# A change to a kernel

A Trainium2 kernel in raw Bass. Each change is traced through the code before it is run; then its result is given, and at the end why.

## The inputs

From the reference program:

~~~python
kernel_name = 'mk_cond_resid_d4_seqx_r4_f68d38'
~~~

The reference program's inputs, by name, type and shape:

~~~text
x: float32 [32, 256, 256]
itok_Sx32_0_1023: int32 [256, 32]
condB_uprev: float32 [32]
condB_tauraws: float32 [32]
cond_256: float32 [32, 64]
condB_bn2: float32 [32]
cond_1024: float32 [32, 256]
itok_B_0_7: int32 [32]
fside_BxSxS_0: float32 [32, 256, 256]
itok_B_0_5: int32 [32]
mask_SxS_bk0: bool [256, 256]
mask_Sx32_bk1: bool [256, 32]
L0_cond_Wq: float32 [256, 256]
L0_cond_bq: float32 [256]
L0_cond_Wk: float32 [256, 256]
L0_cond_bk: float32 [256]
L0_cond_Wv: float32 [256, 256]
L0_cond_bv: float32 [256]
L0_cond_Wo: float32 [256, 256]
L0_cond_bo: float32 [256]
L1_cond_tau_ctx: float32 []
L1_cond_Wg: float32 [256, 512]
L1_cond_bg: float32 [256]
L1_cond_Wn1: float32 [64, 256]
L1_cond_bn1: float32 [64]
L1_cond_Wsoma: float32 [256, 256]
L1_cond_bsoma: float32 [256]
L1_cond_Wtemp: float32 [256, 256]
L1_cond_btemp: float32 [256]
L1_cond_Wout: float32 [256, 256]
L1_cond_gamma: float32 [256]
L1_cond_beta: float32 [256]
L2_cond_W1: float32 [256, 1024]
L2_cond_b1: float32 [1024]
L2_cond_W2: float32 [1024, 192]
L2_cond_b2: float32 [192]
L2_cond_We: float32 [8, 1024, 64]
L2_cond_be: float32 [8, 64]
L3_cond_braak_embed: float32 [6, 256]
~~~

## The kernel

This version passes the check below. Parts that the changes do not touch are left out, as marked.

~~~python
from contextlib import contextmanager, ExitStack
import concourse.bass as bass
from concourse import mybir
F32 = mybir.dt.float32
F32R = mybir.dt.float32r
BF16 = mybir.dt.bfloat16
I32 = mybir.dt.int32
U8 = mybir.dt.uint8
ALU = mybir.AluOpType
ACT = mybir.ActivationFunctionType
AX = mybir.AxisListType
P = 128
S = 256
D = 256
C = D // P
# ... lines 16 to 22 left out
def at_least(eng, sem, value):
    if isinstance(value, int) and value <= 0:
        return
    eng.wait_ge(sem, value)
def landed(n, par):
    return 8 * (n - par) + 16
@contextmanager
def pairs(eng, first, end):
    with eng.Fori(0, (end - first) // 2) as i:
        yield i * 2 + first
def attention_layer(nc, sem_ctx, ctx, t, X, NB, consts):
    def sb(name, shape, dt):
        return ctx.enter_context(nc.sbuf_tensor("a_" + name, shape, dt))
    def ps(name, shape, dt=F32):
        return ctx.enter_context(nc.psum_tensor("a_" + name, shape, dt))
# ... lines 38 to 48 stand in the diff
    st = [sb(f"st{i}", [P, 2, 4, C, S], F32R) for i in range(2)]
    v_pad = [sb(f"v_pad{i}", [P, C, HEADS, 32], F32) for i in range(2)]
    e_all = sb("e", [P, E_BUFS, 4, S], F32)
    e = [e_all[:, i] for i in range(E_BUFS)]
# ... lines 53 to 58 stand in the diff
    att = [sb(f"att{i}", [P, C, S], F32) for i in range(2)]
# ... lines 60 to 82 left out
    bank = ps("bank", [P, C, S])
    d_const, d_idx, d_mask, d_w = (sem(n) for n in ("d_const", "d_idx", "d_mask", "d_w"))
# ... lines 85 to 91 stand in the diff
    d_stack = [[sem(f"d_stack{half}{par}") for par in range(2)] for half in range(2)]
    d_max, mt_done, mrow_done = ([sem(f"{n}{half}") for half in range(2)] for n in ("d_max", "mt", "mrow"))
    s_done, red_done = sem("s_done"), sem("red_done")
    t_done, exp_done, p_done, pv_done = sem("t_done"), sem("exp_done"), sem("p_done"), sem("pv_done")
    raw_done, rden_done = sem("raw"), sem("rden")
    d_row, d_den, d_r, d_rep, d_merge = (sem(n) for n in ("d_row", "d_den", "d_r", "d_rep", "d_merge"))
    att_done, wo_done, x1_done, delta_done = (sem(n) for n in ("att", "wo", "x1", "delta"))
# ... lines 99 to 114 stand in the diff
    def members(g):
# ... lines 116 to 119 left out
    def _(sp):
# ... lines 121 to 124 left out
        sp.dma_start(halves[:], t["halves"]).then_inc(d_const, 16)
# ... lines 126 to 135 stand in the diff
            sp.wait_ge(stack_free[half], n + 1)
            for done, count, term, first, step in ((hi_done, n + 1, 0, 1, 1), (lo_done, 2 * n + 1, 1, 1, 2), (lo_done, 2 * n + 2, 2, 0, 2)):
                sp.wait_ge(done, count)
                for j in (2 * half, 2 * half + 1):
                    sp.dma_start(st[par][term::4, :, j].bitcast(F32), split[par][j::4, first:first + step + 1:step].bitcast(F32))\
                      .then_inc(d_stack[half][par], 16)
# ... lines 142 to 155 stand in the diff
            place_max(n, par, 1)
            at_least(sp, d_x, n * 16)
# ... lines 158 to 170 stand in the diff
            with pairs(sp, 2, NB - 4) as n:
# ... lines 172 to 178 left out
    def _(pool):
# ... lines 180 to 203 left out
        def low_part(n, par, i):
            if i == 0:
                pool.wait_ge(hi_done, n + 1)
                if not (isinstance(n, int) and n < 2):
                    for half in d_stack:
                        pool.wait_ge(half[par], STACK_DMAS * landed(n - 2, par))
            kind, lo, hi = ((1, 3, 2), (0, 0, 1))[i]
            pool.tensor_tensor(split[par][:, lo], full[:, kind], split[par][:, hi].bitcast(F32), ALU.subtract).then_inc(lo_done, 1)
        def residual(n):
            pool.wait_ge(delta_done, n + 1)
            pool.wait_ge(d_x, 16 * (n + 1))
            xo = X[:, :, n * S:n * S + S] if isinstance(n, int) else X[:, :, bass.ds(n * S, S)]
            pool.tensor_tensor(xo, delta[:], xo, ALU.add).then_inc(x1_done, 1)
        def denominators(n, par, half):
# ... lines 218 to 221 left out
            pool.dma_start(den_rows[:, half], raw_v[par][half][1 - half::32].rearrange("j c s -> j (c s)")).then_inc(d_row, 16)
# ... lines 223 to 227 left out
        def merge(n, par):
            pool.dma_start(raw_v[par][0][1::2], raw_v[par][1][1::2]).then_inc(d_merge, 16)
# ... lines 230 to 234 left out
        def spread(n):
            pool.wait_ge(d_r, 16 * (n + 1))
            at_least(pool, att_done, n)
            pool.sem_inc(pool_seen, 1)
# ... lines 239 to 247 stand in the diff
            if finish:
                denominators(n - 1, 1 - par, 0)
            if maxi:
                after_weigh(n, 2)
                weights(n + 1, 1 - par)
            if finish:
                denominators(n - 1, 1 - par, 1)
            if proj:
                after_weigh(n, 3)
                low_part(n + 2, par, 0)
            if finish:
                compact(n - 1)
            if proj:
                after_weigh(n, 4)
# ... lines 262 to 276 stand in the diff
        masks(1, 1)
        weights(0, 0)
        batches(pool, body)
        for half in range(2):
# ... lines 281 to 290 left out
    def _(dve):
# ... lines 292 to 338 left out
        def weigh(n, par, g):
            kc = g % 2
            dve.wait_ge(exp_done, 2 * (n * GROUPS + g + 1))
# ... lines 342 to 351 left out
        def normalize(n, par):
            dve.wait_ge(d_rep, 32 * (n + 1))
            dve.wait_ge(d_merge, 16 * (n + 1))
# ... lines 355 to 361 stand in the diff
                if g > 0:
                    weigh(n, par, g - 1)
                elif finish:
                    weigh(n - 1, 1 - par, GROUPS - 1)
                if g == 4 and not (isinstance(n, int) and n < 2):
                    normalize(n - 2, par)
                if g == 6 and finish:
                    reciprocal(n - 1)
# ... lines 370 to 377 left out
    def _(act):
        act.wait_ge(d_const, 16 * CONST_LOADS)
        act.activation(lam[:], u_all[:], ACT.Exp, scale=-5.0).then_inc(lam_exp, 1)
        act.wait_ge(d_w, 16 * 8)
# ... lines 382 to 387 stand in the diff
            for c in range(C):
                act.activation(full[:, 0, c], bank[:, c], ACT.Identity, bias=bq[:, c:c + 1]).then_inc(qf_done, 1)
        def whole_k(n):
            act.wait_ge(proj_k, n + 1)
# ... lines 392 to 395 left out
        def high_parts(n, par):
            if not (isinstance(n, int) and n < 2):
                for half in d_stack:
                    act.wait_ge(half[par], STACK_DMAS * landed(n - 2, par))
            act.wait_ge(qf_done, C * (n + 1))
            act.wait_ge(kf_done, n + 1)
            act.activation(split[par][:, 1:3], full[:], ACT.Copy).then_inc(hi_done, 1)
# ... lines 403 to 408 left out
        def values(n, par):
            act.wait_ge(proj_v, n + 1)
# ... lines 411 to 417 left out
        def exps(n, g):
            if not (isinstance(n, int) and n == 0 and g < E_BUFS):
                act.wait_ge(pv_done, n * GROUPS + g - E_BUFS + 1)
            for r in range(2):
                act.wait_ge(t_done, 2 * (n * GROUPS + g) + r + 1)
                act.activation(e[g % E_BUFS][:, 2 * r:2 * r + 2], ps_t[r][:], ACT.Exp).then_inc(exp_done, 1)
        def max_rows(n, par, half):
# ... lines 425 to 427 left out
            act.activation(max_row[half][:], bank[0:HEADS // 2, 0], ACT.Copy).then_inc(mrow_done[half], 1)
        def raw(n, par, half):
# ... lines 430 to 432 left out
            act.activation(raw_v[par][half][:], ps_v[:], ACT.Copy).then_inc(raw_done, 1)
        def weight_parts(n, par):
            act.wait_ge(mixn_done, n + 1)
# ... lines 436 to 442 stand in the diff
                if g == 2 and finish:
                    raw(n - 1, 1 - par, 1)
                if g == 6:
                    raw(n, par, 0)
                exps(n, g)
                if g == 5 and maxi:
                    max_rows(n + 1, 1 - par, 0)
                if g == 0 and maxi:
                    weight_parts(n + 1, 1 - par)
                if proj:
                    if g == 0:
                        whole_q(n + 2)
                    elif g == 1:
# ... lines 456 to 463 stand in the diff
        act.activation(decay[:], lam[:], ACT.Exp, scale=-1.0).then_inc(lam_exp, 1)
# ... lines 465 to 469 left out
        for n in range(2):
# ... lines 471 to 480 stand in the diff
        batches(act, body)
        raw(NB - 1, 1, 1)
        projected(NB - 2)
        projected(NB - 1)
# ... lines 485 to 513 stand in the diff
            for j in range(K_SPARSE):
# ... lines 515 to 522 left out
        def score_rows(n, par, g):
# ... lines 524 to 526 left out
            if g % 4 == 0:
                pe.wait_ge(d_stack[half][par], STACK_DMAS * landed(n, par))
# ... lines 529 to 541 left out
        def score_cols(n, par, g):
# ... lines 543 to 545 left out
            if not (isinstance(n, int) and n == 0 and g == 0):
                pe.wait_ge(exp_done, 2 * (n * GROUPS + g))
# ... lines 548 to 554 left out
        def mix_values(n, par, g):
            half, cc, _, kc = members(g)
            pe.wait_ge(p_done, n * GROUPS + g + 1)
            if g == 0:
                pe.wait_ge(v_done, n + 1)
                at_least(pe, raw_done, 2 * n)
            if g == 4:
                pe.wait_ge(raw_done, 2 * n + 1)
            for j in range(4):
                ins = pe.matmul(ps_v[32 * j:32 * j + 32, cc], v_pad[par][:, kc, 4 * (2 * cc + half) + j], e[g % E_BUFS][:, j],
                                start=(g % 4 == 0), stop=(g % 4 == 3), tile_position=(0, 32 * j), skip_group_check=True)
                if j == 2 and g % 4 == 1:
                    ins.then_inc(stack_free[g // 4], 1)
            ins.then_inc(pv_done, 1)
# ... lines 569 to 582 left out
        def project_out(n, par, m):
# ... lines 584 to 591 left out
            for k in range(C):
# ... lines 593 to 599 stand in the diff
                score_cols(n, par, g)
                if g == 0:
                    turn_max(n, 1)
                if g == 5 and maxi:
# ... lines 604 to 611 stand in the diff
                    mix_values(n, par, g - 2)
                elif finish:
                    mix_values(n - 1, 1 - par, GROUPS + g - 2)
                if g == 0 and proj:
                    project_q(n + 2, par)
        pe.wait_ge(d_const, 16 * CONST_LOADS)
        pe.wait_ge(d_w, 16 * 8)
        for m in range(C):
            for k in range(C):
# ... lines 621 to 628 stand in the diff
        project_v(0, 0, 0)
        project_v(0, 0, 1)
        count(1)
# ... lines 632 to 644 left out
TRACES = 32
# ... lines 646 to 650 left out
def trace_layer(nc, sem_ctx, ctx, t, X, NB, consts):
    def sb(name, shape, dt=F32):
        return ctx.enter_context(nc.sbuf_tensor("b_" + name, shape, dt))
    def ps(name, shape, dt=F32):
        return ctx.enter_context(nc.psum_tensor("b_" + name, shape, dt))
    def sem(name):
        return sem_ctx.enter_context(nc.semaphore("b_" + name))
# ... lines 658 to 663 left out
    parts = lambda n, shape: (sb(n + "_hi", shape, F32R), sb(n + "_lo", shape, F32R))
# ... lines 665 to 717 left out
    scaled = wsoma
    pA = ps("pA", [P, C, S])
    pB = ps("pB", [P, 2, S])
    pS = [ps(f"pS{i}", [P, 2, D]) for i in range(2)]
# ... lines 722 to 724 left out
    d_tab, w_hi, w_lo, ones_done = sem("d_tab"), sem("w_hi"), sem("w_lo"), sem("ones")
    xhi_done, xlo_done, chi_done, clo_done, temphi_done, templo_done, mixhi_done, mixlo_done = (
        sem(n) for n in ("xhi", "xlo", "chi", "clo", "temphi", "templo", "mixhi", "mixlo"))
    d_in, v_step, a_set, a_bl, pe_set, set_done = (sem(n) for n in ("d_in", "v_step", "a_set", "a_bl", "pe_set", "set_done"))
# ... lines 729 to 736 left out
        sem(n) for n in ("out_mm", "sq", "std", "rstd", "normed", "back", "scaled", "x2"))
# ... lines 738 to 770 left out
        for i, (w, (hi, lo)) in enumerate(((wn1, wn1_p), (wg, wg_p), (wsoma, wsoma_p), (wtemp, wtemp_p))):
# ... lines 772 to 791 left out
        def body(n, par, has_a, has_c, has_x):
            if has_a:
                low_x(n + 1, 1 - par)
            if has_a:
                decays(n + 1, 1 - par)
            if has_c:
                residual(n - 1)
            if has_x:
                low_context(n + 2)
# ... lines 801 to 809 left out
    def _(dve):
# ... lines 811 to 858 left out
        low = slice(2 * TRACES, 3 * TRACES)
# ... lines 860 to 870 left out
        def modulation(n, par):
# ... lines 872 to 875 left out
            low = slice(TRACES, 2 * TRACES)
# ... lines 877 to 970 left out
        for w, (hi, lo) in ((wn1, wn1_p), (wg, wg_p), (wsoma, wsoma_p), (wtemp, wtemp_p)):
# ... lines 972 to 1058 left out
        def body(n, par, has_a, has_c, has_x):
            if has_a:
                high_x(n + 1, 1 - par)
            if has_c:
                high_temporal(n - 1)
                somas(n - 1)
                output_gate(n - 1)
            if has_a:
                hidden(n + 1)
            if has_c:
                high_mixed(n - 1)
            if has_a:
                mod_rows(n + 1)
                mod_cols(n + 1)
            if has_c:
                deviation(n - 1)
                normalized(n - 1)
            if has_a:
                input_gate(n + 1)
            spread_out(n)
            if has_c:
                scaling(n - 1)
            if has_x:
                high_context(n + 2)
            if has_a:
                turned(n + 1, 1 - par)
# ... lines 1085 to 1101 left out
    def _(pe):
# ... lines 1103 to 1107 left out
        def product(out, w_parts, x_parts, ks, m, width=P, first=True, last=True):
            terms = [(w, x, kw, kx) for kw, kx in ks for w, x in
                     ((w_parts[0], x_parts[0]), (w_parts[1], x_parts[0]), (w_parts[0], x_parts[1]))]
            for i, (w, x, kw, kx) in enumerate(terms):
                ins = pe.matmul(out, w[:, kw, m * P:m * P + width], x[:, kx],
                                start=(first and i == 0), stop=(last and i == len(terms) - 1))
            return ins
# ... lines 1115 to 1190 left out
        def output(n):
            pe.wait_ge(mixlo_done, n + 1)
            for m in range(C):
                ins = product(pZ[:, m], mixed_p, wout_p, [(k, k) for k in range(C)], m)
            ins.then_inc(out_mm, 1)
# ... lines 1196 to 1245 left out
        pe.wait_ge(w_lo, 4)
# ... lines 1247 to 1252 left out
HC = HIDDEN // P
ROUNDS = HC // 2
SHARED = 192
EXPERTS = 8
STAGES = 6
def expert_and_final(nc, sem_ctx, ctx, t, X, NB, consts):
    def sb(name, shape, dt=F32):
        return ctx.enter_context(nc.sbuf_tensor("c_" + name, shape, dt))
    def ps(name, shape, dt=F32):
        return ctx.enter_context(nc.psum_tensor("c_" + name, shape, dt))
    def sem(name):
        return sem_ctx.enter_context(nc.semaphore("c_" + name))
# ... lines 1265 to 1267 left out
    b1 = sb("b1", [P, HC])
    w2 = sb("w2", [P, HC, SHARED])
    w2a_hi, w2a_lo = sb("w2a_hi", [P, HC, P], F32R), sb("w2a_lo", [P, HC, P], F32R)
    w2b_hi = [sb(f"w2b_hi{i}", [P, HC, P], F32R) for i in range(2)]
    w2b_lo = [sb(f"w2b_lo{i}", [P, HC, P], F32R) for i in range(2)]
    we = [sb(f"we{i}", [P, HC, D - SHARED]) for i in range(2)]
# ... lines 1274 to 1278 left out
    key_t = [sb(f"key_t{i}", [P, C, S]) for i in range(2)]
    value = [sb(f"value{i}", [P, C, D]) for i in range(2)]
    x_hi = [sb(f"x_hi{i}", [P, C, S], F32R) for i in range(2)]
    x_lo = [sb(f"x_lo{i}", [P, C, S], F32R) for i in range(2)]
# ... lines 1283 to 1305 stand in the diff
    def batch_of(src, n):
# ... lines 1307 to 1314 stand in the diff
        if NB > 4:
            with pairs(eng, 2, NB - 2) as n:
# ... lines 1317 to 1319 left out
        body(NB - 1, 1, False, False, True)
# ... lines 1321 to 1327 stand in the diff
        for i in range(2):
            sp.dma_start(b2[i][:, 0:1], t["b2"][0:P]).then_inc(d_in, 16)
            sp.dma_start(b2[i][0:SHARED - P, 1:2], t["b2"][P:SHARED]).then_inc(d_in, 16)
        sp.dma_start(embed_all[:], t["embed"].partition_broadcast(P)).then_inc(d_in, 16)
        sp.wait_ge(d_in, 16 * LOADS)
        def load(n, par):
            at = slice(n, n + 1) if isinstance(n, int) else bass.ds(n, 1)
# ... lines 1335 to 1341 stand in the diff
            sp.dma_start(b2[par][SHARED - P:P, 1:2], t["be"][bass.ds(expert, 1)].rearrange("o p f -> p (o f)")).then_inc(d_bias[par], 16)
            if not (isinstance(n, int) and n < 2):
# ... lines 1344 to 1355 stand in the diff
        def body(n, par, ahead, splits, has_3):
            if ahead:
                load(n + 1, 1 - par)
# ... lines 1359 to 1361 left out
    def _(pool):
        def store(n, par):
            pool.wait_ge(y_done, n + 1)
            dst = batch_of(t["out"], n)
# ... lines 1366 to 1381 stand in the diff
    @block.vector
    def _(dve):
        def low_x(n, par):
            dve.wait_ge(xhi_done, n + 1)
            at = slice(n * S, n * S + S) if isinstance(n, int) else bass.ds(n * S, S)
            dve.tensor_tensor(x_lo[par][:], X[:, :, at], x_hi[par][:].bitcast(F32), ALU.subtract).then_inc(xlo_done, 1)
        def split(n, r):
            dve.wait_ge(gelu_done, ROUNDS * n + r + 1)
            if not (isinstance(n, int) and n == 0):
                dve.wait_ge(out_mm, ROUNDS * n + r - (ROUNDS - 1))
            dve.tensor_copy(hid_hi[r][:], hid[r % 2][:]).then_inc(hhi_done, 1)
            dve.wait_ge(hhi_done, ROUNDS * n + r + 1)
            dve.tensor_tensor(hid_lo[r][:], hid[r % 2][:], hid_hi[r][:].bitcast(F32), ALU.subtract).then_inc(hlo_done, 1)
        def residual(n, par):
            dve.wait_ge(out_mm, ROUNDS * (n + 1))
            dve.wait_ge(d_bias[par], landed(n, par))
# ... lines 1398 to 1400 left out
            ins.then_inc(x3_done, 1)
# ... lines 1402 to 1411 stand in the diff
        def normalize(n):
            dve.wait_ge(exp_done, n + 1)
# ... lines 1414 to 1418 left out
        def final(n, par):
            dve.wait_ge(v_mm, n + 1)
            if not (isinstance(n, int) and n < 2):
                dve.wait_ge(stored[par], landed(n - 2, par))
            at = slice(n * S, n * S + S) if isinstance(n, int) else bass.ds(n * S, S)
# ... lines 1424 to 1445 stand in the diff
        low_x(1, 1)
        dve.wait_ge(w_hi, 2)
        dve.tensor_tensor(w2a_lo[:], w2[:, :, 0:P], w2a_hi[:].bitcast(F32), ALU.subtract)
        for i in range(2):
            ins = dve.tensor_tensor(w2b_lo[i][:, :, 0:SHARED - P], w2[:, :, P:SHARED],
                                    w2b_hi[i][:, :, 0:SHARED - P].bitcast(F32), ALU.subtract)
        ins.then_inc(w_lo, 1)
        dve.wait_ge(d_in, 16 * LOADS)
# ... lines 1454 to 1461 stand in the diff
        def high_x(n, par):
            if not (isinstance(n, int) and n < 2):
                act.wait_ge(hid_mm, ROUNDS * (n - 1))
            at = slice(n * S, n * S + S) if isinstance(n, int) else bass.ds(n * S, S)
            act.activation(x_hi[par][:], X[:, :, at], ACT.Copy).then_inc(xhi_done, 1)
        def expert_high(n, par):
# ... lines 1468 to 1474 stand in the diff
                act.wait_ge(hlo_done, ROUNDS * n + r - 1)
            for i in range(2):
                ins = act.activation(hid[r % 2][:, i], pH[r][:, i], ACT.Gelu, bias=b1[:, 2 * r + i:2 * r + i + 1])
            ins.then_inc(gelu_done, 1)
        def exps(n):
# ... lines 1480 to 1482 left out
            for k in range(C):
                ins = act.activation(prob[:, k], pS[:, k], ACT.Exp, bias=neg_max[:, k:k + 1], accum_out=row_sum[:, k:k + 1])
            ins.then_inc(exp_done, 1)
# ... lines 1486 to 1506 stand in the diff
        act.activation(w1_hi[:], w1[:], ACT.Copy).then_inc(w_hi, 1)
        high_x(1, 1)
        act.wait_ge(d_w2, 16)
        act.activation(w2a_hi[:], w2[:, :, 0:P], ACT.Copy)
# ... lines 1511 to 1521 stand in the diff
    def _(pe):
        pe.wait_ge(w_lo, 1)
        def hidden(n, par, r):
            if r == 0:
                pe.wait_ge(xlo_done, n + 1)
            if not (isinstance(n, int) and n == 0):
                pe.wait_ge(gelu_done, ROUNDS * n + r - (ROUNDS - 1))
            terms = [(w, x, k) for k in range(C) for w, x in ((w1_hi, x_hi), (w1_lo, x_hi), (w1_hi, x_lo))]
# ... lines 1530 to 1534 left out
            ins.then_inc(hid_mm, 1)
# ... lines 1536 to 1542 stand in the diff
                for half, (hi, lo) in enumerate(((w2a_hi, w2a_lo), (w2b_hi[par], w2b_lo[par]))):
                    for term, (w, h) in enumerate(((hi, hid_hi[r]), (lo, hid_hi[r]), (hi, hid_lo[r]))):
# ... lines 1545 to 1596 stand in the diff
def build_program(nc, t):
    NB = t["xT"].shape[0]
# ... lines 1599 to 1609 left out
    before = np.concatenate([STEP * np.arange(CHUNKS)[None] - 1 - p[:, None],
                             STEP * np.arange(LATE, CHUNKS)[None] - 1 - P - p[:, None]], 1)
# ... lines 1612 to 1669 left out
~~~

## The check

Each version is built for the chip and then run in the instruction-level simulator with its race detector on. The run must end, and the outputs must be finite and agree with the reference within bounds. A version can fail by a data race, a semaphore race, a deadlock, NaN or inf, wrong values, a read of memory that it has not written, or a refusal by the build. The simulator fills memory that was never written with NaN and refuses most reads of bytes that still belong to an earlier tile.

## Change 1, to the kernel above

~~~diff
--- before.py
+++ after.py
@@ -38,11 +38,15 @@
     def sem(name):
         return sem_ctx.enter_context(nc.semaphore("a_" + name))
     ident, ident_bf, iota_bf = consts["ident"], consts["ident_bf"], consts["iota_bf"]
-    wq, wk, wv, wo = (sb(n, [P, C, D], F32) for n in ("wq", "wk", "wv", "wo"))
+    wq_lo, wk_lo, wv_lo = (sb(n + "_lo", [P, C, D], F32R) for n in ("wq", "wk", "wv"))
+    wq_hi, wk_hi, wv_hi = (sb(n + "_hi", [P, C, D], F32R) for n in ("wq", "wk", "wv"))
+    wo = sb("wo", [P, C, D], F32)
     bias = sb("bias", [P, 4, C], F32)
     bq = sb("bq", [P, C], F32)
     bo_all = sb("bo_all", [P, C], F32)
-    xs = [sb(f"xs{i}", [P, C, S], F32) for i in range(2)]
+    xs = sb("xs", [P, C, S], F32)
+    xs_hi = [sb(f"xs_hi{i}", [P, C, S], F32R) for i in range(2)]
+    xs_lo = [sb(f"xs_lo{i}", [P, C, S], F32R) for i in range(2)]
     full = sb("full", [P, 2, C, S], F32)
     split = [sb(f"split{i}", [P, 4, C, S], F32R) for i in range(2)]
     delta = sb("delta", [P, C, S], F32)
@@ -53,6 +57,7 @@
     top = sb("top", [P, C, 2, HEADS // 2], F32)
     max_row = [sb(f"max_row{half}", [HEADS // 2, S], F32R) for half in range(2)]
     raw_v = [[sb(f"raw{par}{half}", [P, C, S], F32) for half in range(2)] for par in range(2)]
+    wq, wk, wv = raw_v[0][0], raw_v[0][1], raw_v[1][0]
     den, rden = sb("den", [P, 32], F32), sb("rden", [P, 32], F32)
     den_rows, r_rows = (nc.dram_tensor("a_" + n, [4, 2, C * S], F32).ap() for n in ("den_rows", "r_rows"))
     r_rep = sb("r_rep", [P, C, S], F32)
@@ -85,7 +90,7 @@
     set_up, g_step, scaled, lam_exp = (sem(n) for n in ("set_up", "g_step", "scaled", "lam_exp"))
     CAST, LAM, COUNTED, ABSENT, READY = 2, 3, 4, 5, 6
     hot_done, hot_mm, setup_mm = sem("hot"), sem("hot_mm"), sem("setup_mm")
-    d_xs, d_x = [sem("d_xs0"), sem("d_xs1")], sem("d_x")
+    d_xs, d_x = sem("d_xs"), sem("d_x")
     stack_free = [sem("stack_free0"), sem("stack_free1")]
     proj_q, proj_k, proj_v = sem("proj_q"), sem("proj_k"), sem("proj_v")
     qf_done, kf_done, hi_done, lo_done, v_done = (sem(n) for n in ("qf", "kf", "hi", "lo", "v"))
@@ -99,16 +104,19 @@
     mix_done, mixn_done, parts_done, w_ready, m_ready = (sem(n) for n in ("mix", "mixn", "parts", "w_ready", "m_ready"))
     zero, d_absent = sem("zero"), sem("d_absent")
     pool_seen = zero
+    w_lo_done, xs_hi_done, xs_lo_done = sem("w_lo"), sem("xs_hi"), sem("xs_lo")
     def batches(eng, body):
-        body(0, 0, True, True, False)
+        body(0, 0, True, True, True, False)
         for n in range(1, 4):
-            body(n, n % 2, True, True, True)
-        if NB > 6:
-            with pairs(eng, 4, NB - 2) as n:
-                body(n, 0, True, True, True)
-                body(n + 1, 1, True, True, True)
-        body(NB - 2, 0, False, True, True)
-        body(NB - 1, 1, False, False, True)
+            body(n, n % 2, True, True, True, True)
+        if NB > 8:
+            with pairs(eng, 4, NB - 4) as n:
+                body(n, 0, True, True, True, True)
+                body(n + 1, 1, True, True, True, True)
+        body(NB - 4, 0, True, True, True, True)
+        body(NB - 3, 1, False, True, True, True)
+        body(NB - 2, 0, False, False, True, True)
+        body(NB - 1, 1, False, False, False, True)
     STACK_DMAS = TERMS * 2
     CONSTS = ("ident", "iota")
     CONST_LOADS = len(CONSTS) + 2
@@ -126,10 +134,9 @@
         sp.dma_start(u_all[:], t["u"].partition_broadcast(P)).then_inc(d_const, 16)
         for i, name in enumerate(("bq", "bk", "bv", "bo")):
             sp.dma_start(bias[:, i], t[name]).then_inc(d_w, 16)
+        sp.dma_start(xs[:], t["xT"][0].rearrange("(k p) s -> p k s", p=P)).then_inc(d_xs, 16)
         for w, name in ((wq, "wq"), (wk, "wk"), (wv, "wv"), (wo, "wo")):
             sp.dma_start(w[:], t[name].rearrange("(k p) e -> p k e", p=P)).then_inc(d_w, 16)
-        for n in range(2):
-            sp.dma_start(xs[n][:], t["xT"][n].rearrange("(k p) s -> p k s", p=P)).then_inc(d_xs[n], 16)
         sp.dma_start(msk_u[:], t["maskT"].rearrange("(k p) s -> p k s", p=P)).then_inc(d_mask, 16)
         sp.wait_ge(zero, 6)
         def stack(n, par, half):
@@ -142,14 +149,16 @@
         def place_max(n, par, half):
             sp.wait_ge(mrow_done[half], n + 1)
             sp.dma_start(st[par][63::64, 0, 2 * half:2 * half + 2].bitcast(F32), max_row[half][:].bitcast(F32)).then_inc(d_max[half], 16)
+        def staged(n):
+            sp.wait_ge(xs_lo_done, n)
+            sp.dma_start(xs[:], t["xT"][bass.ds(n, 1)].rearrange("o (k p) s -> p (o k) s", p=P)
+                         if not isinstance(n, int) else t["xT"][n].rearrange("(k p) s -> p k s", p=P)).then_inc(d_xs, 16)
+        staged(1)
+        staged(2)
         stack(0, 0, 0)
         stack(0, 0, 1)
         stack(1, 1, 0)
         place_max(0, 0, 0)
-        def staged(n, par):
-            sp.wait_ge(proj_v, n - 1)
-            sp.dma_start(xs[par][:], t["xT"][bass.ds(n, 1)].rearrange("o (k p) s -> p (o k) s", p=P)
-                         if not isinstance(n, int) else t["xT"][n].rearrange("(k p) s -> p k s", p=P)).then_inc(d_xs[par], 16)
         def body(n, par, stage, proj, maxi):
             if maxi:
                 stack(n + 1, 1 - par, 1)
@@ -158,13 +167,12 @@
             sp.dma_start(X[:, :, bass.ds(n * S, S)] if not isinstance(n, int) else X[:, :, n * S:n * S + S],
                          t["xT"][bass.ds(n, 1)].rearrange("o (k p) s -> p (o k) s", p=P)
                          if not isinstance(n, int) else t["xT"][n].rearrange("(k p) s -> p k s", p=P)).then_inc(d_x, 16)
+            if stage:
+                staged(n + 3)
             if proj:
                 stack(n + 2, par, 0)
             if maxi:
                 place_max(n + 1, 1 - par, 0)
-            if stage:
-                staged(n + 3, 1 - par)
-        staged(2, 0)
         body(0, 0, True, True, True)
         body(1, 1, True, True, True)
         if NB > 6:
@@ -239,9 +247,15 @@
             for half in range(2):
                 pool.dma_start(r_rep[half::2].rearrange("p c s -> p (c s)"),
                                r_rows[:, half].unsqueeze(1).to_broadcast([4, DH, C * S])).then_inc(d_rep, 16)
+        def low_weight(i, low, w, high):
+            pool.wait_ge(scaled, 3 + i)
+            pool.tensor_tensor(low[:], w[:], high[:].bitcast(F32), ALU.subtract).then_inc(w_lo_done, 1)
+        def low_xs(n, par):
+            pool.wait_ge(xs_hi_done, n + 1)
+            pool.tensor_tensor(xs_lo[par][:], xs[:], xs_hi[par][:].bitcast(F32), ALU.subtract).then_inc(xs_lo_done, 1)
         def after_weigh(n, g):
             at_least(pool, p_done, n * GROUPS + g)
-        def body(n, par, proj, maxi, finish):
+        def body(n, par, stage, proj, maxi, finish):
             if proj:
                 after_weigh(n, 0)
                 masks(n + 2, par)
@@ -262,15 +276,24 @@
                 low_part(n + 2, par, 1)
             if finish:
                 merge(n - 1, 1 - par)
+            if stage:
+                after_weigh(n, 6)
+                low_xs(n + 3, 1 - par)
             if not (isinstance(n, int) and n < 3):
-                after_weigh(n, 6)
+                after_weigh(n, 7)
                 residual(n - 3)
             if finish:
                 reciprocal_rows(n - 1)
                 spread(n - 1)
+        low_weight(0, wq_lo, wq, wq_hi)
+        low_xs(0, 0)
+        low_weight(1, wk_lo, wk, wk_hi)
+        low_xs(1, 1)
+        low_weight(2, wv_lo, wv, wv_hi)
         for n in range(2):
             for i in range(2):
                 low_part(n, n, i)
+        low_xs(2, 0)
         pool.wait_ge(mix_done, 1)
         pool.wait_ge(d_const, 16 * CONST_LOADS)
         masks(0, 0)
@@ -355,7 +378,7 @@
             if not (isinstance(n, int) and n < 2):
                 dve.wait_ge(wo_done, n - 1)
             dve.tensor_tensor(att[par][:], raw_v[par][0][:], r_rep[:], ALU.mult).then_inc(att_done, 1)
-        def body(n, par, proj, maxi, finish):
+        def body(n, par, stage, proj, maxi, finish):
             for g in range(GROUPS):
                 if maxi:
                     row_max(n + 1, g)
@@ -382,6 +405,15 @@
         act.activation(wq[:], wq[:], ACT.Copy, scale=0.25).then_inc(scaled, 1)
         act.activation(bq[:], bias[:, 0], ACT.Copy, scale=0.25).then_inc(scaled, 1)
         act.wait_ge(scaled, 2)
+        def high_xs(n, par):
+            act.wait_ge(d_xs, 16 * (n + 1))
+            if not (isinstance(n, int) and n < 2):
+                act.wait_ge(proj_v, n - 1)
+            act.activation(xs_hi[par][:], xs[:], ACT.Copy).then_inc(xs_hi_done, 1)
+        act.activation(wq_hi[:], wq[:], ACT.Copy).then_inc(scaled, 1)
+        high_xs(0, 0)
+        for high, w in ((wk_hi, wk), (wv_hi, wv)):
+            act.activation(high[:], w[:], ACT.Copy).then_inc(scaled, 1)
         def whole_q(n):
             act.wait_ge(proj_q, n + 1)
             at_least(act, lo_done, 2 * n)
@@ -436,7 +468,7 @@
             at_least(act, w_ready, n)
             act.activation(dense_w[:], off_t[:], ACT.Identity, bias=mix_n[par][:, 1:2], scale=mix_n[par][:, 2:3])
             act.activation(sparse_w[:], cnt_t[:], ACT.Copy, scale=mix_n[par][:, 0:1]).then_inc(parts_done, 1)
-        def body(n, par, proj, maxi, finish):
+        def body(n, par, stage, proj, maxi, finish):
             for g in range(GROUPS):
                 if g == 0:
                     max_rows(n, par, 1)
@@ -456,8 +488,10 @@
                         whole_k(n + 2)
                     elif g == 2:
                         high_parts(n + 2, par)
-                if g == 4 and maxi:
+                if g == 3 and maxi:
                     values(n + 1, 1 - par)
+                if g == 5 and stage:
+                    high_xs(n + 3, 1 - par)
                 if g == 7 and not (isinstance(n, int) and n < 2):
                     projected(n - 2)
         act.wait_ge(set_up, LAM)
@@ -471,10 +505,12 @@
             whole_q(n)
             whole_k(n)
             if n == 0:
+                high_xs(1, 1)
                 act.wait_ge(zero, 6)
                 values(0, 0)
             high_parts(n, n)
         place_absent()
+        high_xs(2, 0)
         act.wait_ge(set_up, READY)
         weight_parts(0, 0)
         max_rows(0, 0, 0)
@@ -485,29 +521,30 @@
     @block.tensor
     def _(pe):
         def project_q(n, par):
-            pe.wait_ge(d_xs[par], landed(n, par))
+            pe.wait_ge(xs_lo_done, n + 1)
             if isinstance(n, int) and n < 2:
                 at_least(pe, v_done, n)
             else:
                 pe.wait_ge(mrow_done[1], n - 1)
+            product(n, par, wq_lo, wq_hi).then_inc(proj_q, 1)
+        def product(n, par, w_lo, w_hi):
+            terms = [(a, b, k) for k in range(C) for a, b in ((w_hi, xs_hi[par]), (w_lo, xs_hi[par]), (w_hi, xs_lo[par]))]
             for m in range(C):
-                for k in range(C):
-                    ins = pe.matmul(bank[:, m], wq[:, k, m * P:m * P + P], xs[par][:, k], start=(k == 0), stop=(k == C - 1))
-            ins.then_inc(proj_q, 1)
+                for i, (a, b, k) in enumerate(terms):
+                    ins = pe.matmul(bank[:, m], a[:, k, m * P:m * P + P], b[:, k], start=(i == 0), stop=(i == len(terms) - 1))
+            return ins
         def project_k(n, par):
             pe.wait_ge(qf_done, C * (n + 1))
-            for m in range(C):
-                for k in range(C):
-                    ins = pe.matmul(bank[:, m], wk[:, k, m * P:m * P + P], xs[par][:, k], start=(k == 0), stop=(k == C - 1))
-            ins.then_inc(proj_k, 1)
+            product(n, par, wk_lo, wk_hi).then_inc(proj_k, 1)
         def project_v(n, par, m):
             if m == 0:
                 if isinstance(n, int) and n == NB - 1:
                     pe.wait_ge(mrow_done[1], n)
                 else:
                     pe.wait_ge(kf_done, 1 if isinstance(n, int) and n == 0 else n + 2)
-            for k in range(C):
-                ins = pe.matmul(bank[:, m], xs[par][:, k, m * P:m * P + P], wv[:, k], start=(k == 0), stop=(k == C - 1))
+            terms = [(a, b, k) for k in range(C) for a, b in ((xs_hi[par], wv_hi), (xs_hi[par], wv_lo), (xs_lo[par], wv_hi))]
+            for i, (a, b, k) in enumerate(terms):
+                ins = pe.matmul(bank[:, m], a[:, k, m * P:m * P + P], b[:, k], start=(i == 0), stop=(i == len(terms) - 1))
             if m == C - 1:
                 ins.then_inc(proj_v, 1)
         def count(k):
@@ -593,7 +630,7 @@
                 ins = pe.matmul(bank[:, m], wo[:, k, m * P:m * P + P], att[par][:, k], start=(k == 0), stop=(k == C - 1))
             if m == C - 1:
                 ins.then_inc(wo_done, 1)
-        def body(n, par, proj, maxi, finish):
+        def body(n, par, stage, proj, maxi, finish):
             for g in range(GROUPS):
                 if maxi:
                     score_rows(n + 1, 1 - par, g)
@@ -604,8 +641,8 @@
                     turn_max(n + 1, 0)
                 if g == 1 and proj:
                     project_k(n + 2, par)
-                if maxi and g in (3, 4):
-                    project_v(n + 1, 1 - par, g - 3)
+                if maxi and g in (2, 3):
+                    project_v(n + 1, 1 - par, g - 2)
                 if g in (6, 7) and not (isinstance(n, int) and n < 2):
                     project_out(n - 2, par, g - 6)
                 if g > 1:
@@ -621,8 +658,9 @@
                 ins = pe.matmul(ps_t[1][:, 0, m:m + 1], wo[:, k, m * P:m * P + P], bias[:, 2, k:k + 1],
                                 start=(k == 0), stop=(k == C - 1))
         ins.then_inc(setup_mm, 1)
-        pe.wait_ge(scaled, 2)
+        pe.wait_ge(w_lo_done, 1)
         project_q(0, 0)
+        pe.wait_ge(w_lo_done, 3)
         project_k(0, 0)
         pe.wait_ge(set_up, CAST)
         count(0)
@@ -1283,23 +1321,27 @@
     hid = [sb(f"hid{i}", [P, 2, S]) for i in range(2)]
     hid_hi = [sb(f"hid_hi{i}", [P, 2, S], F32R) for i in range(ROUNDS)]
     hid_lo = [sb(f"hid_lo{i}", [P, 2, S], F32R) for i in range(ROUNDS)]
+    key_p = [[sb(f"key_{part}{i}", [P, C, S], F32R) for part in ("hi", "lo")] for i in range(2)]
+    value_p = [[sb(f"value_{part}{i}", [P, C, D], F32R) for part in ("hi", "lo")] for i in range(2)]
     query = sb("query", [P, C, S])
+    query_p = [sb(f"query_{part}", [P, C, S], F32R) for part in ("hi", "lo")]
     neg_max = sb("neg_max", [P, C])
     row_sum = sb("row_sum", [P, C])
     row_inv = sb("row_inv", [P, C])
     prob = sb("prob", [P, C, S])
-    prob_t = sb("prob_t", [P, C, S])
+    prob_t = [sb(f"prob_t_{part}", [P, C, S], F32R) for part in ("hi", "lo")]
     y = [sb(f"y{i}", [P, C, S]) for i in range(2)]
     pH = [ps(f"pH{i}", [P, 2, S]) for i in range(ROUNDS)]
     pO, pS, pT, pV = (ps(n, [P, C, S]) for n in ("pO", "pS", "pT", "pV"))
     d_in = sem("d_in")
     d_exp, d_bias, d_emb, d_key, d_val, stored = ([sem(f"{n}{i}") for i in range(2)]
                                                   for n in ("d_exp", "d_bias", "d_emb", "d_key", "d_val", "stored"))
-    d_w1, d_b1, d_w2, w_hi, w_lo = (sem(n) for n in ("d_w1", "d_b1", "d_w2", "w_hi", "w_lo"))
-    xhi_done, xlo_done, ehi_done, elo_done = (sem(n) for n in ("xhi", "xlo", "ehi", "elo"))
+    d_w1, d_w2, w_hi, w_lo = (sem(n) for n in ("d_w1", "d_w2", "w_hi", "w_lo"))
+    xhi_done, xlo_done, load_hi, load_lo = (sem(n) for n in ("xhi", "xlo", "load_hi", "load_lo"))
     hid_mm, gelu_done, hhi_done, hlo_done, out_mm, x3_done = (sem(n) for n in ("hid_mm", "gelu", "hhi", "hlo", "out_mm", "x3"))
     query_done, s_mm, max_done, exp_done, inv_done, prob_done = (sem(n) for n in ("query", "s_mm", "max", "exp", "inv", "prob"))
-    t_mm, pt_done, v_mm, y_done = (sem(n) for n in ("t_mm", "pt", "v_mm", "y"))
+    t_mm, pthi_done, ptlo_done, v_mm, y_done = (sem(n) for n in ("t_mm", "pthi", "ptlo", "v_mm", "y"))
+    qhi_done, qlo_done = sem("qhi"), sem("qlo")
     def xn(n, k):
         at = slice(n * S, n * S + S) if isinstance(n, int) else bass.ds(n * S, S)
         return X[:, k, at]
@@ -1307,8 +1349,11 @@
         if isinstance(n, int):
             return src[n]
         return src[bass.ds(n, 1)]
-    LOADS = 7
+    LOADS = 8
+    KEY, EXPERT, VALUE = 1, 2, 3
     block = ctx.enter_context(nc.Block())
+    def first_two(n):
+        return isinstance(n, int) and n < 2
     def loop(eng, body):
         body(0, 0, True, True, False)
         body(1, 1, True, True, True)
@@ -1321,7 +1366,7 @@
     @block.sync
     def _(sp):
         sp.dma_start(w1[:], t["w1"].rearrange("(k p) e -> p k e", p=P)).then_inc(d_w1, 16)
-        sp.dma_start(b1[:], t["b1"]).then_inc(d_b1, 16)
+        sp.dma_start(b1[:], t["b1"]).then_inc(d_in, 16)
         sp.dma_start(w2[:], t["w2"].rearrange("(k p) e -> p k e", p=P)).then_inc(d_w2, 16)
         sp.dma_start(expert_i[:], t["expert"]).then_inc(d_in, 16)
         sp.dma_start(stage_i[:], t["stage"]).then_inc(d_in, 16)
@@ -1335,7 +1380,7 @@
             expert = sp.value_load(expert_i[0:1, at], min_val=0, max_val=EXPERTS - 1)
             stage = sp.value_load(stage_i[0:1, at], min_val=0, max_val=STAGES - 1)
             if not (isinstance(n, int) and n < 2):
-                sp.wait_ge(elo_done, n - 1)
+                sp.wait_ge(load_lo, 3 * (n - 2) + EXPERT)
             sp.dma_start(we[par][:], t["we"][bass.ds(expert, 1)].rearrange("o p k e -> p (o k) e")).then_inc(d_exp[par], 16)
             if not (isinstance(n, int) and n < 2):
                 sp.wait_ge(x3_done, n - 1)
@@ -1344,12 +1389,12 @@
                 sp.wait_ge(query_done, n - 1)
             sp.dma_start(embed[par][:], embed_all[:, bass.ds(stage, 1)].rearrange("p o f -> p (o f)")).then_inc(d_emb[par], 16)
             if not (isinstance(n, int) and n < 2):
-                sp.wait_ge(s_mm, n - 1)
+                sp.wait_ge(load_lo, 3 * (n - 2) + KEY)
             src = batch_of(t["keyT"], n)
             sp.dma_start(key_t[par][:], src.rearrange("(k p) s -> p k s", p=P) if isinstance(n, int)
                          else src.rearrange("o (k p) s -> p (o k) s", p=P)).then_inc(d_key[par], 16)
             if not (isinstance(n, int) and n < 2):
-                sp.wait_ge(v_mm, n - 1)
+                sp.wait_ge(load_lo, 3 * (n - 2) + VALUE)
             src = batch_of(t["key"], n)
             sp.dma_start(value[par][:], src.rearrange("(k p) s -> p k s", p=P) if isinstance(n, int)
                          else src.rearrange("o (k p) s -> p (o k) s", p=P)).then_inc(d_val[par], 16)
@@ -1366,16 +1411,26 @@
             pool.dma_start(dst.rearrange("(k p) s -> p k s", p=P) if isinstance(n, int)
                            else dst.rearrange("o (k p) s -> p (o k) s", p=P), y[par][:]).then_inc(stored[par], 16)
         def expert_low(n, par):
-            pool.wait_ge(ehi_done, n + 1)
+            pool.wait_ge(load_hi, 3 * n + EXPERT)
             pool.tensor_tensor(w2b_lo[par][:, :, SHARED - P:P], we[par][:], w2b_hi[par][:, :, SHARED - P:P].bitcast(F32),
-                               ALU.subtract).then_inc(elo_done, 1)
+                               ALU.subtract).then_inc(load_lo, 1)
+        def low_key(n, par):
+            pool.wait_ge(load_hi, 3 * n + KEY)
+            pool.tensor_tensor(key_p[par][1][:], key_t[par][:], key_p[par][0][:].bitcast(F32), ALU.subtract).then_inc(load_lo, 1)
+        def low_value(n, par):
+            pool.wait_ge(load_hi, 3 * n + VALUE)
+            pool.tensor_tensor(value_p[par][1][:], value[par][:], value_p[par][0][:].bitcast(F32), ALU.subtract).then_inc(load_lo, 1)
         def body(n, par, ahead, splits, has_3):
+            low_value(n, par)
+            if not first_two(n):
+                store(n - 2, par)
             if ahead:
+                low_key(n + 1, 1 - par)
                 expert_low(n + 1, 1 - par)
-            if has_3:
-                store(n - 1, 1 - par)
+        low_key(0, 0)
         expert_low(0, 0)
         loop(pool, body)
+        store(NB - 2, 0)
         store(NB - 1, 1)
         for par in range(2):
             pool.wait_ge(stored[par], landed(NB - 2 + par, par))
@@ -1402,10 +1457,18 @@
         def queries(n, par):
             dve.wait_ge(x3_done, n + 1)
             dve.wait_ge(d_emb[par], landed(n, par))
-            at_least(dve, s_mm, n)
+            at_least(dve, qlo_done, n)
             at = slice(n * S, n * S + S) if isinstance(n, int) else bass.ds(n * S, S)
             dve.tensor_tensor(query[:], X[:, :, at], embed[par][:].unsqueeze(1).to_broadcast([P, C, S]), ALU.add)\
                .then_inc(query_done, 1)
+        def low_query(n):
+            dve.wait_ge(qhi_done, n + 1)
+            at_least(dve, s_mm, n)
+            dve.tensor_tensor(query_p[1][:], query[:], query_p[0][:].bitcast(F32), ALU.subtract).then_inc(qlo_done, 1)
+        def low_prob(n):
+            dve.wait_ge(pthi_done, n + 1)
+            at_least(dve, v_mm, n)
+            dve.tensor_tensor(prob_t[1][:], pT[:], prob_t[0][:].bitcast(F32), ALU.subtract).then_inc(ptlo_done, 1)
         def maxima(n):
             dve.wait_ge(s_mm, n + 1)
             dve.tensor_reduce(neg_max[:], pS[:], AX.X, ALU.max, negate=True).then_inc(max_done, 1)
@@ -1424,22 +1487,25 @@
             dve.tensor_tensor(y[par][:], pV[:], X[:, :, at], ALU.add).then_inc(y_done, 1)
         def body(n, par, ahead, splits, has_3):
             if has_3:
-                maxima(n - 1)
+                split(n, 3)
+                low_query(n - 1)
             if ahead:
                 split(n + 1, 0)
+            if not first_two(n):
+                final(n - 2, par)
             if has_3:
+                maxima(n - 1)
                 normalize(n - 1)
             if ahead:
                 split(n + 1, 1)
-                split(n + 1, 2)
             if splits:
                 low_x(n + 2, par)
+            if ahead:
+                split(n + 1, 2)
+            if has_3:
+                low_prob(n - 1)
             residual(n, par)
             queries(n, par)
-            if ahead:
-                split(n + 1, 3)
-            if has_3:
-                final(n - 1, 1 - par)
         low_x(0, 0)
         dve.wait_ge(w_hi, 1)
         dve.tensor_tensor(w1_lo[:], w1[:], w1_hi[:].bitcast(F32), ALU.subtract).then_inc(w_lo, 1)
@@ -1454,8 +1520,11 @@
         for r in range(ROUNDS):
             split(0, r)
         loop(dve, body)
+        low_query(NB - 1)
+        final(NB - 2, 0)
         maxima(NB - 1)
         normalize(NB - 1)
+        low_prob(NB - 1)
         final(NB - 1, 1)
     @block.scalar
     def _(act):
@@ -1468,7 +1537,7 @@
             act.wait_ge(d_exp[par], landed(n, par))
             if not (isinstance(n, int) and n < 2):
                 act.wait_ge(out_mm, ROUNDS * (n - 1))
-            act.activation(w2b_hi[par][:, :, SHARED - P:P], we[par][:], ACT.Copy).then_inc(ehi_done, 1)
+            act.activation(w2b_hi[par][:, :, SHARED - P:P], we[par][:], ACT.Copy).then_inc(load_hi, 1)
         def hidden(n, r):
             act.wait_ge(hid_mm, ROUNDS * n + r + 1)
             if not (isinstance(n, int) and n == 0 and r < 2):
@@ -1486,21 +1555,39 @@
         def turned(n):
             act.wait_ge(t_mm, n + 1)
             at_least(act, v_mm, n)
-            act.activation(prob_t[:], pT[:], ACT.Copy).then_inc(pt_done, 1)
+            act.activation(prob_t[0][:], pT[:], ACT.Copy).then_inc(pthi_done, 1)
+        def high_key(n, par):
+            act.wait_ge(d_key[par], landed(n, par))
+            if not (isinstance(n, int) and n < 2):
+                act.wait_ge(s_mm, n - 1)
+            act.activation(key_p[par][0][:], key_t[par][:], ACT.Copy).then_inc(load_hi, 1)
+        def high_value(n, par):
+            act.wait_ge(d_val[par], landed(n, par))
+            if not (isinstance(n, int) and n < 2):
+                act.wait_ge(v_mm, n - 1)
+            act.activation(value_p[par][0][:], value[par][:], ACT.Copy).then_inc(load_hi, 1)
+        def high_query(n):
+            act.wait_ge(query_done, n + 1)
+            at_least(act, s_mm, n)
+            act.activation(query_p[0][:], query[:], ACT.Copy).then_inc(qhi_done, 1)
         def body(n, par, ahead, splits, has_3):
+            if has_3:
+                high_query(n - 1)
             if ahead:
                 hidden(n + 1, 0)
+            high_value(n, par)
             if has_3:
                 exps(n - 1)
             if ahead:
                 hidden(n + 1, 1)
+                high_key(n + 1, 1 - par)
+                expert_high(n + 1, 1 - par)
                 hidden(n + 1, 2)
             if has_3:
                 turned(n - 1)
             if splits:
                 high_x(n + 2, par)
             if ahead:
-                expert_high(n + 1, 1 - par)
                 hidden(n + 1, 3)
         high_x(0, 0)
         act.wait_ge(d_w1, 16)
@@ -1511,11 +1598,13 @@
         for i in range(2):
             ins = act.activation(w2b_hi[i][:, :, 0:SHARED - P], w2[:, :, P:SHARED], ACT.Copy)
         ins.then_inc(w_hi, 1)
-        act.wait_ge(d_b1, 16)
+        act.wait_ge(d_in, 16 * LOADS)
         for r in range(ROUNDS):
             hidden(0, r)
+        high_key(0, 0)
         expert_high(0, 0)
         loop(act, body)
+        high_query(NB - 1)
         exps(NB - 1)
         turned(NB - 1)
     @block.tensor
@@ -1536,7 +1625,7 @@
         def output(n, par, r):
             pe.wait_ge(hlo_done, ROUNDS * n + r + 1)
             if r == 0:
-                pe.wait_ge(elo_done, n + 1)
+                pe.wait_ge(load_lo, 3 * n + EXPERT)
                 at_least(pe, x3_done, n)
             for i in range(2):
                 m = 2 * r + i
@@ -1545,52 +1634,54 @@
                         ins = pe.matmul(pO[:, half], w[:, m], h[:, i], start=(m == 0 and half == 0 and term == 0),
                                         stop=(m == HC - 1 and half == 1 and term == 2), skip_group_check=True)
             ins.then_inc(out_mm, 1)
-        def scores(n, par):
-            pe.wait_ge(query_done, n + 1)
-            pe.wait_ge(d_key[par], landed(n, par))
-            at_least(pe, exp_done, n)
+        def product(out, w, x):
             for m in range(C):
                 for k in range(C):
-                    ins = pe.matmul(pS[:, m], query[:, k, m * P:m * P + P], key_t[par][:, k], start=(k == 0), stop=(k == C - 1))
-            ins.then_inc(s_mm, 1)
+                    for i, j in ((0, 0), (1, 0), (0, 1)):
+                        ins = pe.matmul(out[:, m], w[i][:, k, m * P:m * P + P], x[j][:, k],
+                                        start=(k == 0 and i == j == 0), stop=(k == C - 1 and j == 1))
+            return ins
+        def scores(n, par):
+            pe.wait_ge(qlo_done, n + 1)
+            pe.wait_ge(load_lo, 3 * n + KEY)
+            at_least(pe, exp_done, n)
+            product(pS, query_p, key_p[par]).then_inc(s_mm, 1)
         def turn(n):
             pe.wait_ge(prob_done, C * (n + 1))
-            at_least(pe, pt_done, n)
+            at_least(pe, ptlo_done, n)
             for k in range(C):
                 for m in range(C):
                     ins = pe.transpose(pT[:, m, k * P:k * P + P], prob[:, k, m * P:m * P + P], ident[:])
             ins.then_inc(t_mm, 1)
         def mix_values(n, par):
-            pe.wait_ge(pt_done, n + 1)
-            pe.wait_ge(d_val[par], landed(n, par))
+            pe.wait_ge(ptlo_done, n + 1)
+            pe.wait_ge(load_lo, 3 * n + VALUE)
             at_least(pe, y_done, n)
-            for m in range(C):
-                for k in range(C):
-                    ins = pe.matmul(pV[:, m], value[par][:, k, m * P:m * P + P], prob_t[:, k], start=(k == 0), stop=(k == C - 1))
-            ins.then_inc(v_mm, 1)
+            product(pV, value_p[par], prob_t).then_inc(v_mm, 1)
         def body(n, par, ahead, splits, has_3):
             if ahead:
                 hidden(n + 1, 1 - par, 0)
+            if not first_two(n):
+                mix_values(n - 2, par)
+            output(n, par, 0)
             if has_3:
                 scores(n - 1, 1 - par)
-            output(n, par, 0)
             if ahead:
                 hidden(n + 1, 1 - par, 1)
             output(n, par, 1)
             if ahead:
                 hidden(n + 1, 1 - par, 2)
+            output(n, par, 2)
             if has_3:
                 turn(n - 1)
-            output(n, par, 2)
             if ahead:
                 hidden(n + 1, 1 - par, 3)
             output(n, par, 3)
-            if has_3:
-                mix_values(n - 1, 1 - par)
         for r in range(ROUNDS):
             hidden(0, 0, r)
         pe.wait_ge(w_lo, 2)
         loop(pe, body)
+        mix_values(NB - 2, 0)
         scores(NB - 1, 1)
         turn(NB - 1)
         mix_values(NB - 1, 1)
~~~

### Trace

1. The hunks, in order.
 - Attention buffers: `wq_hi/lo`, `wk_hi/lo`, `wv_hi/lo` as F32R; `xs` becomes one buffer, with `xs_hi[2]` and `xs_lo[2]`. `wq, wk, wv` become names for `raw_v[0][0]`, `raw_v[0][1]`, `raw_v[1][0]`.
 - Semaphores: single `d_xs`; new `w_lo_done`, `xs_hi_done`, `xs_lo_done`. `batches` passes a sixth argument, `stage`, and splits off NB-4 and NB-3.
 - SP: one early load of `xs`, `staged(1)`, `staged(2)`, and `staged(n + 3)` moved before `stack(n + 2, par, 0)`.
 - Pool: `low_weight`, `low_xs`, and a prologue that interleaves them.
 - DVE: signature only.
 - ACT: `high_xs`, three weight high parts, `values` moved to g 3, and prologue calls `high_xs(1, 1)` and `high_xs(2, 0)`.
 - PE: three-term products for q, k, v into `bank`; waits on `xs_lo_done` and `w_lo_done`; `project_v` at g 2 and 3.
 - Expert stage: `key_p`, `value_p`, `query_p`, two-part `prob_t`; `load_hi`/`load_lo` counted by KEY, EXPERT, VALUE; `d_b1` folded into `d_in`; final mixing delayed by one batch on PE, DVE and Pool.

2. Buffers. `raw_v` parts are `[P, C, S]` and the weights `[P, C, D]`, with S = D = 256, so the shapes match at 2 KiB per partition. Is a weight still needed when `raw` writes it? `raw(0, 0, 0)` runs on ACT at g 6 of batch 0, after value mixing, which depends on the projections. PE waits `w_lo_done` 3 before `project_k(0, 0)`, and that count comes after the last Pool read of `wv`. The reuse is ordered. Attention growth is 6 KiB for weights and 6 KiB for `xs`; the total cannot be formed because many buffers are left out.

3. Weight parts. ACT waits `d_w` at 16 * 8, which covers four biases and four weights. It scales `wq` (`scaled` 1), then `bq` (`scaled` 2), then waits `scaled` 2 before `act.activation(wq_hi[:], wq[:], ACT.Copy).then_inc(scaled, 1)`, giving 3. Then come `high_xs(0, 0)`, and `wk_hi` and `wv_hi` giving 4 and 5. Pool waits `3 + i`, that is 3, 4, 5. The counts agree, and each low part has its high part and its raw weight written. Pool touches SBUF only, so the operands are legal for GpSimd.

4. First `xs`. SP loads batch 0, `d_xs` 16. `high_xs(0, 0)` waits 16 * 1 and raises `xs_hi_done` to 1. Pool `low_xs(0, 0)` waits 1 and raises `xs_lo_done` to 1. PE `project_q(0, 0)` waits `w_lo_done` 1 and `xs_lo_done` 1, and both arrive. `staged(1)` waits `xs_lo_done` 1 and overwrites `xs` after both reads of batch 0, since `low_xs` itself follows the ACT read. It also stands behind `sp.wait_ge(zero, 6)`, whose producers are partly left out. This part can proceed if `zero` arrives.

5. The prologue by hand. Pool issues in this order:
 `low_weight(0, wq_lo, wq, wq_hi)`, `low_xs(0, 0)`, `low_weight(1, wk_lo, wk, wk_hi)`, `low_xs(1, 1)`, `low_weight(2, wv_lo, wv, wv_hi)`.
 After the first three, `w_lo_done` = 2 and `xs_lo_done` = 1. The fourth begins with `pool.wait_ge(xs_hi_done, n + 1)` for n = 1, so it needs `xs_hi_done` 2. Pool stands there until ACT runs `high_xs(1, 1)`.

6. Can ACT reach `high_xs(1, 1)`? After the weight high parts, the loop `for n in range(2):` runs `whole_q(0)`, `whole_k(0)`, then under `if n == 0:` `high_xs(1, 1)`. `whole_q(0)` waits `proj_q` 1, which `project_q(0, 0)` gives, subject to its other waits. `whole_k` opens with `act.wait_ge(proj_k, n + 1)`, so `proj_k` must reach 1 first. The increment for it is `product(n, par, wk_lo, wk_hi).then_inc(proj_k, 1)` in `project_k`.

7. Can PE reach `project_k(0, 0)`? The lines are `project_q(0, 0)`, `pe.wait_ge(w_lo_done, 3)`, `project_k(0, 0)`. The count 3 needs all three calls of `low_weight`, as each adds 1 and no other line of the diff increments this new semaphore. The third call stands behind Pool's `low_xs(1, 1)`.
 The chain closes: PE waits for Pool's `low_weight(2)`; Pool waits for ACT's `high_xs(1, 1)`; ACT waits for PE's `project_k(0, 0)`.

8. Is there any way out? Could another line raise `xs_hi_done` to 2? Its only increment is in `high_xs`, and the calls are (0, 0), (1, 1), (2, 0) and those in the ACT body; the last two come later in ACT's stream. Could `w_lo_done` be raised elsewhere? It is created by this change and incremented only in `low_weight`. Could Pool run `low_weight(2)` before the blocked wait? The Trainium skill's architecture page gives each engine its own instruction stream and program counter, synchronized only by semaphores, so a wait in Pool's stream is passed in order. Left-out lines predate the change and cannot name the new semaphores. Could one of them increment `proj_k`? Such a line would have shifted the `n + 1` counts in the passing code, where `project_k` adds exactly 1 per batch. The cycle depends on no timing.

9. Remaining attention places, briefly. `high_xs(n)` for n of 2 and more waits `proj_v` n - 1, which covers the last reads of `xs_hi[par]` by batch n - 2. Pool overwrites `xs_lo[par]` after `xs_hi_done` n + 1, hence after that same wait. In the steady state `staged(n + 3)` waits `xs_lo_done` n + 3, the low part of batch n + 2. The `stage` argument is True for batches up to NB-4, so batch NB-1 is staged last. These counts agree.

10. Expert stage, briefly. ACT order is key 0, expert 0, then value 0, key 1, expert 1, so `load_hi` at 3n + 1, 2, 3 matches KEY, EXPERT, VALUE. Pool follows the same order for `load_lo`. `LOADS` 8 matches the added `b1` load. `low_prob` reads `pT` after `pthi_done`, and `turn` waits `ptlo_done`, so the PSUM bank is ordered between engines. The added SBUF there is 8 + 8 + 4 + 2 = 22 KiB, and the full sum again depends on buffers that are left out. Nothing here comes before the prologue stall.

11. Weighing. The three-engine cycle at the start of the attention layer is certain on every schedule, and precedes any output. A space refusal would come earlier, at build, but no printed sum shows one. The forecast is that the run stops with PE on `w_lo_done` 3, Pool on `xs_hi_done` 2 and ACT on `proj_k` 1.

Verdict before the run: it deadlocks (chance of passing: 2 in 100).

### Result

The version deadlocked.

~~~text
DeadlockException: Deadlock detected!
simulate(): machine quiescent with 27 timeline(s) still parked — deadlock:
  core 0 I-1625: parked on SemWait { wait: SyncWait { sync_type: semaphore, id: 116, ant_name: Some("a_proj_k"), wait_mode: sem_ge_imm, wait_value: Some(1), wait_reg: None }, receive_overhead_ns: 8 }
  core 0 I-2618: parked on SemWait { wait: SyncWait { sync_type: semaphore, id: 157, ant_name: Some("a_w_lo"), wait_mode: sem_ge_imm, wait_value: Some(3), wait_reg: None }, receive_overhead_ns: 12 }
  core 0 I-380: parked on SemWait { wait: SyncWait { sync_type: semaphore, id: 158, ant_name: Some("a_xs_hi"), wait_mode: sem_ge_imm, wait_value: Some(2), wait_reg: None }, receive_overhead_ns: 35 }
[cut]
~~~

## Trying a fix

Step 7's cycle is the one in the cut message: `a_proj_k` 1 parks ACT, `a_w_lo` 3 parks PE, and `a_xs_hi` 2 parks Pool at `low_xs(1, 1)`. The third `low_weight` must precede that wait; PE's count of 3 still guards `wk_lo` and `wv_lo`.

~~~diff
--- before.py
+++ after.py
@@ -289,6 +289,6 @@
         low_xs(0, 0)
         low_weight(1, wk_lo, wk, wk_hi)
+        low_weight(2, wv_lo, wv, wv_hi)
         low_xs(1, 1)
-        low_weight(2, wv_lo, wv, wv_hi)
         for n in range(2):
             for i in range(2):
~~~

`low_weight(2)` needs only `scaled` 5, which ACT gives before `whole_q(0)`. `w_lo_done` then reaches 3, `project_k(0, 0)` releases `whole_k(0)`, and `high_xs(1, 1)` releases Pool. All counts stay the same and no space is added. The remaining risk is a later fault that the stall hid, likely around `place_absent` and `high_xs(2, 0)`, whose surroundings are left out; the printed waits of the expert stage agree. Chance of passing: 86 in 100.

The patched version passed the check.

The pass confirms that the swap cures the fault and that the check finds no later one; the patched version was not run on a chip. Pool's `low_xs(1, 1)` gives up its place before the third low part. "must precede that wait" is too strong: `project_k(0, 0)` reads only `wk_lo` of the low weights, so PE could wait for 2 there and for 3 before `project_v(0, 0, 0)`.

## Why change 1 failed

The rule that decides the case is that each engine passes its own waits in program order; the architecture page of the Trainium skill gives each engine its own instruction stream. Before the change, PE waited for `scaled` 2, raised early on ACT, and nothing stood between `project_q(0, 0)` and `project_k(0, 0)`. The cycle depends on no timing, so a chip would hang too (not run).

The trace in hindsight. The forecast was right. Steps 5 to 7 decided it, and step 8 closed the ways out; step 11 named the three parked waits with their values. The recounts hold: `scaled` 3, 4, 5; 6 KiB plus 6 KiB in attention; 8 + 8 + 4 + 2 = 22 KiB in the expert stage. The result settles the open space doubt of steps 2 and 10, since the failing version was built and simulated. Step 4 left the producers of `zero` open; the pass of the patched version shows that the count arrives.

To carry over. When a change splits a prologue over several engines, walk each engine's list in order, and for every wait on a shared count check that no increment it needs stands behind a wait that is fed, directly or through other engines, by work that the waiting engine issues only after its own wait. Either issue the work that feeds the count before such a wait, or let the wait ask only for the parts its next product reads, here 2 for `project_k` and 3 for `project_v`.
